# A change to a kernel

A Trainium2 kernel in raw Bass. Each change is traced through the code before it is run; then its result is given, and at the end why.

## The inputs

From the reference program:

~~~python
kernel_name = 'mk_hybrid_d1_jaxref_r8_64bb93'
~~~

The reference program's inputs, by name, type and shape:

~~~text
L0_attn_a_x: float32 [8, 512, 128]
L0_attn_a_Wq: float32 [128, 128]
L0_attn_a_Wk: float32 [128, 128]
L0_attn_a_Wv: float32 [128, 128]
L0_attn_a_Wb: float32 [16, 128]
L0_attn_a_Wo: float32 [128, 128]
L0_attn_a_conv_q: float32 [128, 4]
L0_attn_a_conv_k: float32 [128, 4]
L0_attn_a_conv_v: float32 [128, 4]
L0_attn_a_o_norm_w: float32 [8]
L0_attn_b_Wq: float32 [128, 128]
L0_attn_b_Wk: float32 [128, 128]
L0_attn_b_Wv: float32 [128, 128]
L0_attn_b_Wo: float32 [128, 128]
L0_attn_b_bo: float32 [128]
L0_ffn_Wg: float32 [128, 8]
L0_ffn_W1: float32 [8, 128, 256]
L0_ffn_W2: float32 [8, 256, 128]
~~~

## The kernel

This version passes the check below. Parts that the changes do not touch are left out, as marked.

~~~python
from contextlib import ExitStack
import concourse.bass as bass
from concourse import mybir
F32 = mybir.dt.float32
F32R = mybir.dt.float32r
I32 = mybir.dt.int32
ALU = mybir.AluOpType
ACT = mybir.ActivationFunctionType
AX_X = mybir.AxisListType.X
B, L, D = 8, 512, 128
H, HD = 16, 8
KC = 4
# ... lines 13 to 20 left out
O_GROUPS = ((0, 6), (6, 12), (12, NB))
# ... lines 22 to 30 left out
TILE = 128
ROOM = [NT * len(group) + TILE for group in GROUPS]
TILES = [2 * NT * len(group) // TILE + E for group in GROUPS]
FIRST_TILE = [sum(TILES[:g]) for g in range(len(GROUPS) + 1)]
# ... lines 35 to 48 left out
def build(nc, d, out):
    with ExitStack() as ctx:
# ... lines 51 to 54 left out
        ident = sb("ident", [128, 128])
        ones_block = sb("ones_block", [128, 128])
# ... lines 57 to 59 left out
        wqkv = sb("wqkv", [128, 3, D])
        wtap_h = sb("wtap_h", [128, 3 * KC + 1, D], F32R)
        wtap_l = sb("wtap_l", [128, 3 * KC + 1, D], F32R)
# ... lines 63 to 87 left out
        xnT_h = sb("xnT_h", [128, B, KC - 1 + CH], F32R)
        xnT_l = sb("xnT_l", [128, B, KC - 1 + CH], F32R)
# ... lines 90 to 105 left out
        wtap = prod_mem[:, 0:(3 * KC + 1) * D].rearrange("p (k f) -> p k f", f=D)
# ... lines 107 to 111 left out
        group_size = max(end - first for first, end in O_GROUPS)
# ... lines 113 to 148 left out
        x_b = sb("x_b", [128, J, D])
# ... lines 150 to 174 left out
        before = sb("before", [128, 128])
# ... lines 176 to 187 left out
        def slot(r):
            return GROUPS[GROUP_OF[r]].index(r)
        weight_mem = wqkv[:].rearrange("p k d -> p (k d)")
# ... lines 191 to 200 left out
        sizes = [("sel_shift", SLOTS * 2 * J * E), ("row_shift", SLOTS * 2 * J), ("past", E * STEPS), ("starts", E * E),
                 ("started", MOST_TILES * E), ("tile_row", MOST_TILES), ("tile_table", len(GROUPS) * MOST_TILES * 2),
                 ("pad_at", len(GROUPS) * E), ("tiles", 2 * E), ("first", MOST_TILES), ("expert", MOST_TILES),
# ... lines 204 to 233 left out
        TB, QB, KB, MB, XB, ZB, YB = 0, 1, 2, 3, 4, 5, 7
        staged_at = [[bank[:, at, HD * CH // 2 * part:HD * CH // 2 * (part + 1)] for at in (TB, YB)] for part in range(2)]
# ... lines 236 to 253 left out
        xnT_rest, taps_scaled, prep_loaded = sem("xnT_rest"), sem("taps_scaled"), sem("prep_loaded")
        taps_high, taps_low, w1_split = sem("taps_high"), sem("taps_low"), sem("w1_split")
        taps_loaded = [sem(f"taps_loaded_{z}") for z in "kvq"]
        k_squared, k_norms, k_norm_max = sem("k_squared"), sem("k_norms"), sem("k_norm_max")
        k_norm_log, k_norm_ready = sem("k_norm_log"), sem("k_norm_ready")
        projected, sig_exp, sig_log = sem("projected"), sem("sig_exp"), sem("sig_log")
        sig_ready, beta_exp, beta_log = sem("sig_ready"), sem("beta_exp"), sem("beta_log")
        beta_ready, silu_ready = sem("beta_ready"), sem("silu_ready")
        squared, norms, norm_max = sem("squared"), sem("norms"), sem("norm_max")
        norm_log, norm_ready, qk_ready = sem("norm_log"), sem("norm_ready"), sem("qk_ready")
# ... lines 264 to 280 left out
        added, odd_added, mixed = sem("added"), sem("odd_added"), sem("mixed")
        x2_stored, last_stored, kept = sem("x2_stored"), sem("last_stored"), sem("kept")
        xb_loaded, qk_projected, phi_low = sem("xb_loaded"), sem("qk_projected"), sem("phi_low")
        phi_exp, phi_ready, v_projected = sem("phi_exp"), sem("phi_ready"), sem("v_projected")
        v_ready, qbd_ready = sem("v_ready"), sem("qbd_ready")
        k_transposed, ktok_ready, scores = sem("k_transposed"), sem("ktok_ready"), sem("scores")
        att_ready, numer, lin_part = sem("att_ready"), sem("numer"), sem("lin_part")
        lin_ready = sem("lin_ready")
        state_parts, state_masked, state_ready = sem("state_parts"), sem("state_masked"), sem("state_ready")
        lin_transposed, linT_ready, lin_projected = sem("lin_transposed"), sem("linT_ready"), sem("lin_projected")
        x3_ready = sem("x3_ready")
        psum_inv = sem("psum_inv")
        selected, positioned, rows_ready, route_part = sem("selected"), sem("positioned"), sem("rows_ready"), sem("route_part")
        tabled, padded, combined = sem("tabled"), sem("padded"), sem("combined")
        mid_stored, out_stored = sem("mid_stored"), sem("out_stored")
        scattered = [sem(f"scattered_{k}") for k in range(2)]
        gathered = [sem(f"gathered_{k}") for k in range(2)]
        tile_loaded = [sem(f"tile_loaded_{k}") for k in range(BUFFERS)]
        tile_stored = [sem(f"tile_stored_{k}") for k in range(len(ys))]
# ... lines 300 to 305 stand in the diff
                   (state_mask[:], d["state_mask"]), (head_mask[:], d["head_mask"]), (wqk_b[:], d["wqk_b"]),
                   (wv_b[:], d["wv_b"]), (wo_b[:], d["wo_b"]), (bo_rows[:], d["bo_rows"])]
        POOL_ALL = 10
        HALF = CH // 2
        FIRST = [i * (BS - 1) - i * (i - 1) // 2 for i in range(BS)]
        PRE_OPS = 2 + (BS - 1) + 2 * (BS - 1)
        GROUP_OPS = BS + 4
        NG = len(O_GROUPS)
        ROUTE_OPS = 10
        CONSTS, SELECT_OPS, TABLE_OPS = 6 + 2 * len(GROUPS), 8, 20
        PAIRS_OF = FIRST_TILE[-1] // 2
        logits_at = bank[:, MB, 0:J * E].rearrange("p (j e) -> p j e", j=J)
        place_at = bank[:, MB, 3 * J * E:4 * J * E].rearrange("p (j e) -> p j e", j=J)
        count_at = bank[:, MB, 4 * J * E:4 * J * E + E]
        def numer_bank(c, j):
            return TB if j % 2 == 0 else MB if c else XB
        def dense_route(n):
            return DENSE[n]
        def dense_below(r):
            return len([k for k in DENSE if k < r])
        def same_parity(r):
            return len([k for k in SPARSE if k < r and k % 2 == r % 2])
        def scaled_even(n):
            return EV * (n - NCH + 2)
        block = ctx.enter_context(nc.Block())
        @block.sync
        def _(sp):
            def load_x(c):
                taken = held(sp, J * c)
                sp.wait_ge(go, 1)
                if due(taken):
                    sp.wait_ge(xn_ready, taken)
                sp.dma_start(x_in[:].rearrange("p j d -> p (j d)"), d["x"][c]).then_inc(x_loaded, 16)
            def first_x(c):
                sp.wait_ge(xn_ready, J)
                sp.dma_start(x_in[:].rearrange("p j d -> p (j d)"), d["x"][c]).then_inc(x_loaded, 16)
# ... lines 342 to 352 stand in the diff
                store_qkv(c, 2, v_stored)
            def beta_out(c):
                sp.wait_ge(beta_ready, c + 1)
                sp.dma_start(s_beta[c].rearrange("b h t -> h b t"),
                             beta_T[:].rearrange("h (b t) -> h b t", b=B)).then_inc(beta_stored, 16)
            def k_in(c):
                sp.wait_ge(k_stored, 16 * (c + 1))
                if c:
                    sp.wait_ge(staged, 6 * c)
                    sp.wait_ge(qk_products, 2 * c)
                sp.dma_start(pin[:, 0].rearrange("p d t -> p (d t)"),
                             s_qkv[c, 1].rearrange("b (h d) t -> (b h) (d t)", h=H)).then_inc(k_loaded, 16)
            def v_in(c):
                sp.wait_ge(v_stored, 16 * (c + 1))
                if c:
                    sp.wait_ge(pre, PRE_OPS * (c - 1) + BS + 1)
                sp.dma_start(pin[:, 1].rearrange("p d t -> p (d t)"),
                             s_qkv[c, 2].rearrange("b (h d) t -> (b h) (d t)", h=H)).then_inc(v_loaded, 16)
            def beta_in(c):
                sp.wait_ge(beta_stored, 16 * (c + 1))
                if c:
                    sp.wait_ge(pre, PRE_OPS * (c - 1) + BS + 1)
                sp.dma_start(beta_p[:], s_beta[c].rearrange("b h t -> (b h) t")).then_inc(beta_loaded, 16)
# ... lines 376 to 407 left out
                load_xr(c)
            def store_mid(c):
                this = held(sp, EV * (c + 1))
                sp.wait_ge(go, 1)
                sp.wait_ge(odd_added, this)
                sp.dma_start(s_x[c], x_odd[:].rearrange("p j d -> p (j d)")).then_inc(x2_stored, 16)
            def load_mid(c):
                last, stored = held(sp, c), held(sp, 16 * (c + 1))
                sp.wait_ge(go, 1)
                if c < N1:
                    sp.wait_ge(x2_stored, stored)
                if due(last):
                    sp.wait_ge(kept, last)
                    sp.wait_ge(xn_ready, J * (NCH + c))
                if c >= N1:
                    sp.wait_ge(mid_stored, 16 * (NCH - N1))
                sp.dma_start(x_b[:].rearrange("p j d -> p (j d)"), s_x[c]).then_inc(xb_loaded, 16)
            def store_out(n, half):
                part = slice(J // 2 * half, J // 2 * (half + 1))
# ... lines 427 to 458 stand in the diff
                k_in(i + 1)
                if i >= 3:
                    store_mid(i - 3)
                if i:
                    heads_store(o)
                    heads_load(o)
                    load_xr(o)
                q_in(i + 1)
                if prep:
                    v_out(i + 2)
                    beta_out(i + 2)
                    v_in(i + 2)
                    beta_in(i + 2)
                    k_out(i + 2)
                    q_out(i + 2)
                if far:
                    load_x(i + 4)
            store_mid(NCH - 4)
            heads_out(NCH - 2)
# ... lines 478 to 490 left out
            def tile_load(p):
                g = sum(2 * p >= first for first in FIRST_TILE[1:])
# ... lines 493 to 519 left out
            def tile_store(p):
                g = sum(2 * p >= first for first in FIRST_TILE[1:])
                first = TILE * (2 * p - FIRST_TILE[g])
                sp.wait_ge(tile_out, p + 1)
                sp.dma_start(s_ys[g][first:first + 2 * TILE].rearrange("(h p) d -> p h d", h=2),
                             ys[p % len(ys)].rearrange("p (h d) -> p h d", h=2)).then_inc(tile_stored[p % len(ys)], 16)
            def store_sparse(r):
                sp.wait_ge(combined, 2 * (SPARSE.index(r) + 1))
# ... lines 528 to 671 left out
        def _(pool):
            nc.gpsimd.memset(one_col[:], 1.0).then_inc(go, 1)
            nc.gpsimd.memset(xnT_h[:, :, 0:KC - 1].bitcast(F32), 0.0).then_inc(pool_ready, 1)
            nc.gpsimd.memset(xnT_l[:, :, 0:KC - 1].bitcast(F32), 0.0).then_inc(pool_ready, 1)
# ... lines 676 to 735 left out
            def delta_outputs(c, g):
                first, end = O_GROUPS[g]
                n, at = slice(first, end), GROUP_OPS * (NG * c + g)
                oq = oq_mem[:, oq_size * (g % 2):oq_size * (g % 2) + (end - first) * BS * HD * (HD + 1)].rearrange(
                    "p (n j m d) -> p n j m d", j=BS, m=HD, d=HD + 1)
                later = later_u[:, :, 0:end - first]
# ... lines 742 to 750 left out
                for j in range(BS):
                    s_at = hist[:, first + (j > 0):end + (j > 0), :, :, BS]
# ... lines 753 to 797 left out
            def lin_keep(c):
                pool.wait_ge(xb_loaded, 16 * (c + 2))
                if c:
                    pool.wait_ge(x3_ready, c)
                tt(x_keep[:], x_b[:], bc(bo_rows[:], 1, J), ALU.add).then_inc(kept, 1)
            def scatter(r):
                k, g = SPARSE.index(r), GROUP_OF[r]
# ... lines 805 to 812 left out
            def gather(r):
                k, g = SPARSE.index(r), GROUP_OF[r]
# ... lines 815 to 852 left out
        def _(act):
# ... lines 854 to 873 left out
            def xn_centre(c):
                act.wait_ge(x_loaded, 16 * c)
                act.wait_ge(xn_transposed, c)
                norm_centre(x_in, xn, neg_mean, c - 2, mean_ready, xn_centred)
# ... lines 878 to 881 left out
            def prep_xn(c):
                xn_centre(c)
                xn_rstd(c)
                xn_scale(c)
            def first_lin_centre():
                act.wait_ge(xb_loaded, 16 * 2)
                act.wait_ge(xn_transposed, NCH)
                norm_centre(x_b, xn, neg_mean, NCH - 2, mean_ready, xn_centred)
# ... lines 890 to 903 left out
            def delta_stage(c, late):
# ... lines 905 to 907 left out
                else:
                    act.wait_ge(pre, PRE_OPS * (c + 1))
                    act.wait_ge(taps_low, len(TAPS))
# ... lines 911 to 919 left out
            def prep_xnT(c, first=False, tb=KB):
                act.wait_ge(xn_transposed, c + 1)
                if due(4 * c):
                    act.wait_ge(projected, 4 * c)
                if not first:
                    for x in (xnT_h, xnT_l):
                        nc.scalar.copy(x[:, :, 0:KC - 1], x[:, :, CH:CH + KC - 1]).then_inc(halo_kept, 1)
                    act.wait_ge(halo_kept, 2 * c)
                nc.scalar.copy(xnT_h[:, :, KC - 1:], bank[:, tb, :].rearrange("p (b t) -> p b t", b=B)
                               ).then_inc(xnT_ready, 1)
            def prep_sigmoid(c, z):
                src = bank[:, (QB, KB, QB)[z], :]
                act.wait_ge(projected, 4 * c + z + 1)
                nc.scalar.activation(sig[:, z], src, ACT.Exp, scale=-1.0).then_inc(sig_exp, 1)
                act.wait_ge(sig_exp, 3 * c + z + 1)
                nc.scalar.activation(sig[:, z], sig[:, z], ACT.Ln, bias=one_col[:]).then_inc(sig_log, 1)
                act.wait_ge(sig_log, 3 * c + z + 1)
                nc.scalar.activation(sig[:, z], sig[:, z], ACT.Exp, scale=-1.0).then_inc(sig_ready, 1)
            def prep_beta(c):
                act.wait_ge(projected, 4 * c + 4)
# ... lines 940 to 946 left out
            def prep_square(c):
                act.wait_ge(silu_ready, 3 * c + 2)
# ... lines 949 to 1011 left out
            def moe_scale(n, e, wide=True, first=False):
# ... lines 1013 to 1015 left out
                if e % 2 == 0:
                    if due(EV * n + e // 2):
                        act.wait_ge(added, EV * n + e // 2)
                    if first:
# ... lines 1020 to 1035 left out
            def step1(i, prep=True, out=True, moe=True, tail=True, ahead=True, far=True, dense=True):
# ... lines 1037 to 1046 left out
                if prep:
                    prep_xnT(c)
                if moe:
                    moe_expert(n, 2)
                if far:
                    xn_centre(c + 1)
# ... lines 1053 to 1123 left out
            def lin_ktok(c, half):
# ... lines 1125 to 1129 left out
                nc.scalar.copy(k_tok[:, 4 * half:4 * half + 4], bank[:, (YB, TB)[half], :].rearrange(
# ... lines 1131 to 1140 left out
                nc.scalar.copy(xsT[p % 2], bank[:, ZB + p % 2, 0:2 * TILE]).then_inc(tile_xT, 1)
            def tile_relu(p):
                act.wait_ge(tile_z, p + 1)
                if p >= 2:
                    act.wait_ge(tile_y, p - 1)
                nc.scalar.activation(hid_tile[p % 2], bank[:, ZB + p % 2, :], ACT.Relu).then_inc(tile_hid, 1)
            def tile_take(p):
                act.wait_ge(tile_y, p + 1)
                if p >= len(ys):
                    act.wait_ge(tile_stored[p % len(ys)], 16 * (p // len(ys)))
                nc.scalar.copy(ys[p % len(ys)], bank[:, XB, 0:2 * D]).then_inc(tile_out, 1)
            def first_rstd(c):
                act.wait_ge(mv_ready, J * (c + 1))
                if c:
                    act.wait_ge(xn_ready, J * c)
                nc.scalar.activation(rstd[:], mv[:, :, 1], ACT.Ln, bias=eps_ln[:]).then_inc(rstd_log, 1)
                act.wait_ge(rstd_log, c + 1)
                nc.scalar.activation(rstd[:], rstd[:], ACT.Exp, scale=-0.5).then_inc(rstd_ready, 1)
            def taps_round(g):
                act.wait_ge(taps_scaled, g + 1)
# ... lines 1161 to 1186 stand in the diff
                act.wait_ge((norms, k_norms)[z], c + 1)
                nc.scalar.activation(rqk[:, z], at, ACT.Relu, bias=neg_l2[:]).then_inc((norm_max, k_norm_max)[z], 1)
                act.wait_ge((norm_max, k_norm_max)[z], c + 1)
                nc.scalar.activation(rqk[:, z], rqk[:, z], ACT.Ln, bias=eps_l2[:]).then_inc((norm_log, k_norm_log)[z], 1)
                act.wait_ge((norm_log, k_norm_log)[z], c + 1)
                nc.scalar.activation(at, rqk[:, z], ACT.Exp, scale=-0.5).then_inc((norm_ready, k_norm_ready)[z], 1)
            def w1_round():
                act.wait_ge(w_loaded, 16 * len(WEIGHTS))
                nc.scalar.copy(w1_h[:], w1).then_inc(w1_split, 1)
            nc.scalar.preload_act_table_set("natural_log_exp_and_others")
            act.wait_ge(go, 1)
            act.wait_ge(pool_ready, POOL_ALL)
# ... lines 1199 to 1225 stand in the diff
            xn_scale(2)
            step1(0, out=False, moe=False)
            step1(1, moe=False)
            step1(2, tail=False)
            with act.Fori(3, NCH - 3) as i:
                step1(i)
            step1(NCH - 3, far=False)
            step1(NCH - 2, prep=False, far=False)
            step1(NCH - 1, prep=False, ahead=False, far=False, dense=False)
            moe_scale(5, 7, wide=False)
            lin_xT(0)
            lin_exp(0)
            lin_v(0)
            lin_heads(0, 0)
            lin_ktok(0, 0)
            lin_heads(0, 1)
            out_square(7)
            lin_ktok(0, 1)
            out_norm(7)
# ... lines 1245 to 1511 left out
        def _(pe):
            def prep_transpose(c, tb=KB):
# ... lines 1514 to 1516 left out
                if tb == KB:
                    pe.wait_ge(qk_ready, 2 * c)
                for j in range(J):
                    last = nc.tensor.transpose(bank[:, tb, 128 * j:128 * j + 128], xn[:, j], ident[:])
# ... lines 1521 to 1527 left out
            def prep_project(c, z):
# ... lines 1529 to 1531 left out
                if z < 2:
                    if due(c):
                        pe.wait_ge(qk_ready, 2 * c)
                else:
                    pe.wait_ge(silu_ready, 3 * c + 1)
                split_matmul(bank[:, (QB, KB, QB)[z], :],
                             [(KC * z + k, slice(k, k + CH)) for k in range(KC)]).then_inc(projected, 1)
            def prep_beta(c):
                pe.wait_ge(silu_ready, 3 * c + 2)
                split_matmul(bank[:, KB, :], [(3 * KC, slice(KC - 1, KC - 1 + CH))]).then_inc(projected, 1)
            def prep_norms(c):
                pe.wait_ge(squared, c + 1)
                pe.wait_ge(silu_ready, 3 * c + 3)
                pe.wait_ge(beta_exp, c + 1)
                for z in range(2):
                    last = nc.tensor.matmul(bank[:, QB + z, :], ones_block[:], sq[:, z], start=True, stop=True)
                last.then_inc(norms, 1)
            def out_norms(c):
# ... lines 1550 to 1556 left out
                nc.tensor.matmul(bank[:, MB, :], ones_block[:], osq[:], start=True, stop=True).then_inc(o_norms, 1)
# ... lines 1558 to 1563 left out
            def moe_transpose(n):
                pe.wait_ge(xf_ready, J * (n + 1))
                for j in range(J):
                    last = nc.tensor.transpose(bank[:, MB, 128 * j:128 * j + 128], (xf_at[n % 2] if isinstance(n, int) and n >= SPARSE[0] else xf)[:, j], ident[:])
# ... lines 1568 to 1589 left out
            def moe_down(n, e, wide=True, first=False):
                pe.wait_ge(hid_ready, FC * (E * n + e + 1))
                if e % 2 == 0 and wide and not first:
# ... lines 1593 to 1598 left out
                elif first:
# ... lines 1600 to 1608 left out
            def moe_expert(n, e, wide=True, first=False):
                moe_up(n, e)
                if e >= 1:
                    moe_down(n, e - 1, wide, first and e <= 2)
            def lin_turn(c):
# ... lines 1614 to 1616 left out
                else:
                    pe.wait_ge(qk_ready, 2 * NCH)
                for j in range(J):
                    last = nc.tensor.transpose(bank[:, YB if c else KB, 128 * j:128 * j + 128], xn[:, j], ident[:])
                last.then_inc(xn_transposed, 1)
            def lin_project(c):
# ... lines 1623 to 1625 left out
                else:
                    pe.wait_ge(qk_ready, 2 * NCH)
# ... lines 1628 to 1658 left out
                    moe_up(n, 5)
                    moe_down(n, 4, wide=False)
                    moe_up(n, 6)
                if out:
                    moe_transpose(o)
                if moe:
                    moe_down(n, 5, wide=False)
                    moe_up(n, 7)
                if prep:
                    prep_beta(c)
                if moe:
                    moe_down(n, 6, wide=False)
                if out:
                    moe_route(o, split=dense)
                if prep:
                    prep_norms(c)
                if moe:
                    moe_down(n, 7, wide=False)
            def first_project(c, name):
# ... lines 1678 to 1685 stand in the diff
                    pe.wait_ge(silu_ready, 2)
                terms = [(3 * KC, slice(KC - 1, KC - 1 + CH))] if name == "beta" else [
# ... lines 1688 to 1711 stand in the diff
            step1(0, out=False, moe=False)
            step1(1, moe=False)
            step1(2)
            with pe.Fori(3, NCH - 2) as i:
                step1(i)
            step1(NCH - 2, prep=False)
            step1(NCH - 1, prep=False, dense=False)
            def lin_values(c):
                pe.wait_ge(xnT_ready, NCH + c + 1)
                if c == 0:
                    pe.wait_ge(step, 4 * NB * NCH)
                for b in range(B):
                    for par in range(2):
                        last = nc.tensor.matmul(bank[64 * par:64 * par + 64, YB, 64 * b:64 * b + 64],
                                                xbT[:, CH * b:CH * b + CH], wv_b[:, par], start=True, stop=True)
                last.then_inc(v_projected, 1)
            def lin_ktok(c, half):
                pe.wait_ge(phi_ready, 3 * (c + 1))
                if half == 0:
# ... lines 1731 to 1735 left out
                for q in range(4):
                    last = nc.tensor.transpose(bank[:, (YB, TB)[half], 128 * q:128 * q + 128],
                                               phi_k[:, 4 * half + q].rearrange("p r t -> p (r t)"), ident[:])
# ... lines 1739 to 1787 left out
            def lin_state(c, k):
# ... lines 1789 to 1792 left out
                for b in range(4 * k, 4 * k + 4):
                    at = HALF_STATE * (b % 4)
                    for r in range(2):
                        rows = slice(64 * r, 64 * r + 64)
                        last = nc.tensor.matmul(bank[rows, TB, at:at + HALF_STATE], k_tok[:, b, rows],
# ... lines 1798 to 1800 left out
            def lin_transpose(c):
# ... lines 1802 to 1804 left out
                for j in range(J):
                    last = nc.tensor.transpose(bank[:, MB, 128 * j:128 * j + 128], lin[:, j], ident[:])
# ... lines 1807 to 1813 left out
            def place(r):
                k, g = SPARSE.index(r), GROUP_OF[r]
# ... lines 1816 to 1829 left out
            def tile_turn(p):
# ... lines 1831 to 1835 left out
                for h in range(2):
                    last = nc.tensor.transpose(bank[:, ZB + p % 2, TILE * h:TILE * (h + 1)], xs[2 * (p % BUFFERS) + h], ident[:])
                last.then_inc(tile_turned, 1)
            def tile_up(p):
# ... lines 1840 to 1847 left out
                g = sum(2 * p >= first for first in FIRST_TILE[1:])
# ... lines 1849 to 2241 left out
        def _(dve):
# ... lines 2243 to 2254 left out
            def prep_xnT_rest(c, tb=KB):
                dve.wait_ge(xnT_ready, c + 1)
                tt(xnT_l[:, :, KC - 1:], bank[:, tb, :].rearrange("p (b t) -> p b t", b=B),
                   xnT_h[:, :, KC - 1:].bitcast(F32), ALU.subtract).then_inc(xnT_rest, 1)
            def prep_silu(c, z):
                dve.wait_ge(sig_ready, 3 * c + z + 1)
                if due(16 * c):
                    dve.wait_ge((q_stored, k_stored, v_stored)[z], 16 * c)
                tt(qkv[:, z], bank[:, (QB, KB, QB)[z], :], sig[:, z], ALU.mult).then_inc(silu_ready, 1)
            def prep_qk(c):
                dve.wait_ge(norm_ready, c + 1)
                tt(qkv[:, 1], qkv[:, 1], bank[:, KB, :], ALU.mult).then_inc(qk_ready, 1)
                stt(qkv[:, 0], qkv[:, 0], QSCALE, bank[:, QB, :], ALU.mult, ALU.mult).then_inc(qk_ready, 1)
            def delta_take(c, first=False):
                if first:
# ... lines 2270 to 2275 left out
            def delta_products(c, n, first=False):
                for g, (begin, _) in enumerate(O_GROUPS):
                    if g and n == begin - 1 and not first:
# ... lines 2279 to 2300 left out
            def delta_kdot(c):
                dve.wait_ge(pre, PRE_OPS * c + BS)
                red(kdot[:], kk[:].rearrange("p d k n -> p k n d"), AX_X, ALU.add).then_inc(kdot_ready, 1)
# ... lines 2304 to 2308 left out
            def delta_sum(c, g):
                first, end = O_GROUPS[g]
# ... lines 2311 to 2315 left out
                red(o_p[:, :, BS * first:BS * end].rearrange("p m t -> p t m"),
                    oq_mem[:, oq_size * (g % 2):oq_size * (g % 2) + (end - first) * BS * HD * (HD + 1)].rearrange(
# ... lines 2318 to 2418 left out
                for j in range(J):
                    last = stt(x2[:, j], bank[:, y_bank(e, True), 128 * j:128 * j + 128], gate_now[:, j, e:e + 1],
                               x2[:, j] if e else rows_at[dense_route(n)][:, j], ALU.mult, ALU.add)
                    if e == E - 1 and j == J // 2 - 1:
                        last.then_inc(mixed, 1)
                last.then_inc(mixed, 1)
            def first_stats(c, src):
                dve.wait_ge((x_loaded, xb_loaded)[c], 16)
                if c:
                    dve.wait_ge(rstd_log, c)
                stats(src, bn6, mv, bn_done, mv_ready, c)
            def first_xn(c, src):
                dve.wait_ge(rstd_ready, c + 1)
                if c:
                    dve.wait_ge(xn_transposed, c)
                for j in range(J):
                    normed(xn, src, mv, rstd, j, xn_ready)
            def taps_scale(g):
                z = (1, 2, 0)[g]
# ... lines 2438 to 2451 stand in the diff
            def first_k(c):
                dve.wait_ge(k_norm_ready, c + 1)
                tt(qkv[:, 1], qkv[:, 1], bank[:, FIRST_BANKS[c]["k"], :], ALU.mult).then_inc(qk_ready, 1)
            def first_q(c):
                dve.wait_ge(norm_ready, c + 1)
                stt(qkv[:, 0], qkv[:, 0], QSCALE, bank[:, FIRST_BANKS[c]["q"], :], ALU.mult, ALU.mult).then_inc(qk_ready, 1)
            def w1_rest():
                dve.wait_ge(w1_split, 1)
                tt(w1_l[:], w1, w1_h[:].bitcast(F32), ALU.subtract).then_inc(w1_split, 1)
            def out_weights():
                dve.wait_ge(w_loaded, 16 * len(WEIGHTS))
                ts(wo_n[:], wo_a[:], onorm[:], None, ALU.mult).then_inc(w1_split, 1)
            by_step = wv[:].rearrange("p f (n j) -> p f j n", j=BS)
            k_step = pin[:, 0].rearrange("p d (n j) -> p d j n", j=BS)
            def first_keys():
                dve.wait_ge(k_loaded, 16)
                dve.wait_ge(beta_loaded, 16)
                tt(wv[:, 0:HD], pin[:, 0], bc(beta_p[:], 1, HD), ALU.mult).then_inc(pre, 1)
                dve.wait_ge(pre, 1)
                for i in range(BS - 1):
                    tt(kk[:, :, FIRST[i]:FIRST[i + 1]], by_step[:, 0:HD, i + 1:], bc(k_step[:, :, i], 2, BS - 1 - i),
                       ALU.mult).then_inc(pre, 1)
                dve.wait_ge(v_loaded, 16)
                tt(wv[:, HD:2 * HD], pin[:, 1], bc(beta_p[:], 1, HD), ALU.mult).then_inc(pre, 1)
            def first_solve():
                base = 2 + BS - 1
                dve.wait_ge(kdot_ready, 1)
                for i in range(BS - 1):
                    part = wv_part[:, :, 0:BS - 1 - i]
                    dve.wait_ge(pre, base + 2 * i)
                    tt(part, bc(by_step[:, :, i], 2, BS - 1 - i), bc(kdot[:, FIRST[i]:FIRST[i + 1]], 1, 2 * HD), ALU.mult
                       ).then_inc(pre, 1)
                    dve.wait_ge(pre, base + 2 * i + 1)
                    tt(by_step[:, :, i + 1:], by_step[:, :, i + 1:], part, ALU.subtract).then_inc(pre, 1)
            dve.wait_ge(pool_ready, POOL_ALL)
            def between(i, blk, gap, prep, out, moe, ahead, dense):
# ... lines 2488 to 2492 left out
                elif at == (1, 3):
                    if prep:
                        prep_xnT_rest(c)
# ... lines 2496 to 2501 left out
                elif at == (5, 0):
                    if ahead:
                        delta_kdot(i + 1)
# ... lines 2505 to 2549 left out
                elif at == (15, 1):
                    if out and dense:
                        moe_pick_sum(o, close=True)
                elif at == (15, 2):
                    if out and dense:
                        moe_pick_inverse(o)
                elif at == (15, 3):
                    if prep:
                        prep_qk(c)
                    if out and dense:
                        moe_weights(o, close=True)
            def step1(i, prep=True, out=True, moe=True, ahead=True, first=False, dense=True):
                delta_take(i, first)
                for blk in range(NB):
                    delta_products(i, blk, first)
                    between(i, blk, 0, prep, out, moe, ahead, dense)
                    delta_u(i, blk)
                    between(i, blk, 1, prep, out, moe, ahead, dense)
                    delta_outer(i, blk)
                    between(i, blk, 2, prep, out, moe, ahead, dense)
# ... lines 2570 to 2600 stand in the diff
            step1(2)
            with dve.Fori(3, NCH - 2) as i:
                step1(i)
            step1(NCH - 2, prep=False)
            step1(NCH - 1, prep=False, ahead=False, dense=False)
            def lin_pre(c):
                dve.wait_ge(xb_loaded, 16 * (c + 2))
                stats(x_b, bn6, mv, bn_done, mv_ready, c + 1)
            def lin_xn(c):
                dve.wait_ge(rstd_ready, NCH + c + 1)
                dve.wait_ge(xn_transposed, NCH + c)
                for j in range(J):
                    normed(xn, x_b, mv, rstd, j, xn_ready)
            def lin_phi_low(c):
                dve.wait_ge(qk_projected, c + 1)
                ts(phi_min[:], bank[:, QB:QB + 2, :], 0.0, None, ALU.min).then_inc(phi_low, 1)
            def lin_phi(c):
                dve.wait_ge(phi_exp, c + 1)
                if c:
                    dve.wait_ge(numer, J * c)
# ... lines 2621 to 2646 left out
            def lin_state(c, k):
                dve.wait_ge(state_parts, 2 * c + k + 1)
                for r in range(2):
                    rows = slice(64 * r, 64 * r + 64)
                    tt(dstate[rows, 4 * k:4 * k + 4].rearrange("p b h e -> p b (h e)"),
                       bank[rows, TB, 0:4 * HALF_STATE].rearrange("p (b f) -> p b f", b=4),
# ... lines 2653 to 2668 left out
            def select(n):
                k, ranks = SPARSE.index(n), routing(True)[0]
# ... lines 2671 to 2683 left out
            def rows(n):
                k = SPARSE.index(n)
# ... lines 2686 to 2692 left out
            def gates(n):
                k = SPARSE.index(n)
# ... lines 2695 to 2705 left out
            def table(g):
                one, many, base = slice(0, 1), TILES[g], TABLE_OPS * g
                steps = ROOM[g] // TILE - 1
                first, expert, offset = [low[name][one, 0:many] for name in ("first", "expert", "offset")]
                counts, number = low["counts"], tile_number[one, 0:many]
                dve.wait_ge(positioned, SPARSE.index(GROUPS[g][-1]) + 1)
# ... lines 2712 to 2731 left out
                red(first, started[:, 0:many], AX_X, ALU.max).then_inc(tabled, 1)
                dve.wait_ge(tabled, base + 13)
                tt(offset, number, first, ALU.subtract).then_inc(tabled, 1)
# ... lines 2735 to 2739 left out
            def back(g):
                k, count = SPARSE.index(GROUPS[g][0]), len(GROUPS[g])
# ... lines 2742 to 2751 left out
            def combine(n):
                k, x = SPARSE.index(n), rows_at[n]
# ... lines 2754 to 2955 left out
def kernel(**inputs):
# ... lines 2957 to 2967 left out
    arrays = {
        "x": rows(a("attn_a_x")),
        "wqkv": np.stack([a("attn_a_Wq").T, a("attn_a_Wk").T, a("attn_a_Wv").T], axis=1),
        "conv": np.broadcast_to(convs[None], (128, 3, KC, D)).reshape(128, 3 * KC, D),
        "wbeta": np.pad(a("attn_a_Wb").T, ((0, 0), (0, D - H))),
# ... lines 2973 to 2981 left out
        "ident": np.eye(128, dtype=f),
        "ones_block": (p[:, None] // HD == p[None] // HD).astype(f),
# ... lines 2984 to 2997 left out
~~~

## The check

Each version is built for the chip and then run in the instruction-level simulator with its race detector on. The run must end, and the outputs must be finite and agree with the reference within bounds. A version can fail by a data race, a semaphore race, a deadlock, NaN or inf, wrong values, a read of memory that it has not written, or a refusal by the build. The simulator fills memory that was never written with NaN and refuses most reads of bytes that still belong to an earlier tile.

## Change 1, to the kernel above

~~~diff
--- before.py
+++ after.py
@@ -300,6 +300,7 @@
         tile_turned, tile_xT, tile_z = sem("tile_turned"), sem("tile_xT"), sem("tile_z")
         tile_hid, tile_y, tile_out = sem("tile_hid"), sem("tile_y"), sem("tile_out")
         TAPS = [slice(KC, 2 * KC), slice(2 * KC, 3 * KC + 1), slice(0, KC)]
+        FIRST_NTH = {(0, 0): 1, (0, 1): 2, (1, 0): 3, (0, 2): 4, (1, 1): 5, (1, 2): 6}
         FIRST_BANKS = [dict(k=KB, v=ZB, beta=XB, q=QB), dict(k=MB, v=ZB + 1, beta=XB, q=ZB)]
         WEIGHTS = [(w1, d["w1"]), (wo_a[:], d["wo_a"]), (onorm[:], d["onorm"]), (wg[:], d["wg"]),
                    (w2[:], d["w2"]), (causal[:], d["causal"]),
@@ -342,11 +343,11 @@
             def store_qkv(c, z, stored):
                 sp.dma_start(s_qkv[c, z].rearrange("b p t -> p b t"),
                              qkv[:, z, :].rearrange("p (b t) -> p b t", b=B)).then_inc(stored, 16)
-            def q_out(c):
-                sp.wait_ge(qk_ready, 2 * (c + 1))
+            def q_out(c, first=False):
+                sp.wait_ge(qk_ready, 3 if first else 2 * (c + 1))
                 store_qkv(c, 0, q_stored)
-            def k_out(c):
-                sp.wait_ge(qk_ready, 2 * c + 1)
+            def k_out(c, first=False):
+                sp.wait_ge(qk_ready, 2 if first else 2 * c + 1)
                 store_qkv(c, 1, k_stored)
             def v_out(c, first=False):
                 sp.wait_ge(silu_ready, 3 * c + (2 if first else 3))
@@ -427,32 +428,32 @@
                 sp.wait_ge(mixed, MIXES * (n - N1) + E + half)
                 sp.dma_start(out[dense_route(n) - NCH][:, D * part.start:D * part.stop], x2[:, part].rearrange("p j d -> p (j d)")
                              ).then_inc(last_stored, 16)
+            load_x(0)
             sp.dma_start(wtap[:, KC:2 * KC], d["conv"][:, KC:2 * KC]).then_inc(taps_loaded[0], 16)
-            load_x(0)
+            sp.dma_start(wqkv[:], d["wqkv"]).then_inc(taps_loaded[0], 16)
+            sp.dma_start(ident[:], d["ident"]).then_inc(prep_loaded, 16)
+            sp.dma_start(wtap[:, 3 * KC], d["wbeta"]).then_inc(taps_loaded[1], 16)
+            sp.dma_start(wtap[:, 2 * KC:3 * KC], d["conv"][:, 2 * KC:3 * KC]).then_inc(taps_loaded[1], 16)
+            sp.dma_start(x_b[:].rearrange("p j d -> p (j d)"), d["x"][1]).then_inc(xb_loaded, 16)
+            sp.dma_start(ones_block[:], d["ones_block"]).then_inc(taps_loaded[2], 16)
             sp.dma_start(wtap[:, 0:KC], d["conv"][:, 0:KC]).then_inc(taps_loaded[2], 16)
-            sp.dma_start(x_b[:].rearrange("p j d -> p (j d)"), d["x"][1]).then_inc(xb_loaded, 16)
-            sp.dma_start(ident[:], d["ident"]).then_inc(prep_loaded, 16)
-            sp.dma_start(wqkv[:], d["wqkv"]).then_inc(taps_loaded[0], 16)
-            sp.dma_start(wtap[:, 2 * KC:3 * KC], d["conv"][:, 2 * KC:3 * KC]).then_inc(taps_loaded[1], 16)
-            sp.dma_start(wtap[:, 3 * KC], d["wbeta"]).then_inc(taps_loaded[1], 16)
-            sp.dma_start(ones_block[:], d["ones_block"]).then_inc(prep_loaded, 16)
             for dst, src in WEIGHTS:
                 sp.dma_start(dst, src).then_inc(w_loaded, 16)
+            first_x(2)
+            k_out(0)
+            beta_out(0)
+            k_in(0)
+            beta_in(0)
             v_out(0, first=True)
-            beta_out(0)
-            first_x(2)
             v_in(0)
-            beta_in(0)
-            k_out(0)
-            k_in(0)
-            q_out(0)
+            k_out(1, first=True)
+            q_out(0, first=True)
             q_in(0)
+            beta_out(1)
+            beta_in(1)
             v_out(1, first=True)
-            beta_out(1)
-            k_out(1)
+            v_in(1)
             q_out(1)
-            v_in(1)
-            beta_in(1)
             load_x(3)
             for i in range(NCH - 1):
                 prep, far, o = i + 2 < NCH, i + 4 < NCH, i - 1
@@ -1161,26 +1162,28 @@
                 nc.scalar.copy(wtap_h[:, TAPS[g]], wtap[:, TAPS[g]]).then_inc(taps_high, 1)
             def first_sigmoid(c, r):
                 z, name = ((1, "k"), (2, "v"), (0, "q"))[r]
-                act.wait_ge(projected, 4 * c + (1, 2, 4)[r])
+                act.wait_ge(projected, 4 * c + (1, 3, 4)[r])
                 if c:
                     act.wait_ge(*((k_norms, c), (silu_ready, 2), (norms, c))[r])
                 nc.scalar.activation(sig[:, z], bank[:, FIRST_BANKS[c][name], :], ACT.Exp, scale=-1.0).then_inc(sig_exp, 1)
-                act.wait_ge(sig_exp, 3 * c + r + 1)
+                act.wait_ge(sig_exp, FIRST_NTH[c, r])
                 nc.scalar.activation(sig[:, z], sig[:, z], ACT.Ln, bias=one_col[:]).then_inc(sig_log, 1)
-                act.wait_ge(sig_log, 3 * c + r + 1)
+                act.wait_ge(sig_log, FIRST_NTH[c, r])
                 nc.scalar.activation(sig[:, z], sig[:, z], ACT.Exp, scale=-1.0).then_inc(sig_ready, 1)
             def first_beta(c):
-                act.wait_ge(projected, 4 * c + 3)
+                act.wait_ge(projected, 4 * c + 2)
                 if c:
                     act.wait_ge(beta_stored, 16)
                 nc.scalar.activation(beta_T[:], bank[0:H, FIRST_BANKS[c]["beta"], :], ACT.Exp, scale=-1.0
                                      ).then_inc(beta_exp, 1)
+            def first_beta_log(c):
                 act.wait_ge(beta_exp, c + 1)
                 nc.scalar.activation(beta_T[:], beta_T[:], ACT.Ln, bias=one_col[0:H]).then_inc(beta_log, 1)
+            def first_beta_end(c):
                 act.wait_ge(beta_log, c + 1)
                 nc.scalar.activation(beta_T[:], beta_T[:], ACT.Exp, scale=-1.0).then_inc(beta_ready, 1)
             def first_square(c, z):
-                act.wait_ge(silu_ready, 3 * c + (3, 1)[z])
+                act.wait_ge(silu_ready, FIRST_NTH[c, (2, 0)[z]])
                 nc.scalar.activation(sig[:, z], qkv[:, z], ACT.Square).then_inc((squared, k_squared)[z], 1)
             def first_norm(c, z):
                 at = bank[:, FIRST_BANKS[c]["qk"[z]], :]
@@ -1199,27 +1202,31 @@
             first_rstd(0)
             taps_round(0)
             prep_xnT(0, first=True, tb=TB)
+            taps_round(1)
             first_rstd(1)
-            taps_round(1)
             taps_round(2)
             first_sigmoid(0, 0)
+            first_beta(0)
+            first_square(0, 1)
+            first_beta_log(0)
+            first_norm(0, 1)
+            first_beta_end(0)
+            prep_xnT(1, tb=TB)
             first_sigmoid(0, 1)
-            first_square(0, 1)
-            first_beta(0)
-            prep_xnT(1, tb=TB)
-            first_norm(0, 1)
             w1_round()
+            first_sigmoid(1, 0)
             first_sigmoid(0, 2)
-            first_sigmoid(1, 0)
+            first_square(1, 1)
+            xn_centre(2)
+            first_norm(1, 1)
             first_square(0, 0)
-            xn_centre(2)
+            first_beta(1)
+            first_beta_log(1)
             first_norm(0, 0)
+            first_beta_end(1)
             first_sigmoid(1, 1)
             first_sigmoid(1, 2)
             first_square(1, 0)
-            first_square(1, 1)
-            first_beta(1)
-            first_norm(1, 1)
             first_norm(1, 0)
             xn_rstd(2)
             delta_stage(0, False)
@@ -1678,8 +1685,8 @@
                 if name == "k":
                     pe.wait_ge(xnT_ready, c + 1)
                     pe.wait_ge(xnT_rest, c + 1)
-                if c == 0 and name != "beta":
-                    pe.wait_ge(taps_low, "kvq".index(name) + 1)
+                if c == 0:
+                    pe.wait_ge(taps_low, dict(k=1, beta=2, v=2, q=3)[name])
                 if c and name == "beta":
                     pe.wait_ge(beta_exp, c)
                 if c and name == "q":
@@ -1688,24 +1695,26 @@
                     (KC * "qkv".index(name) + k, slice(k, k + CH)) for k in range(KC)]
                 split_matmul(bank[:, FIRST_BANKS[c][name], :], terms).then_inc(projected, 1)
             def first_norms(c, z):
+                if c == 0:
+                    pe.wait_ge(taps_loaded[2], 16 * 2)
                 pe.wait_ge((squared, k_squared)[z], c + 1)
                 nc.tensor.matmul(bank[:, FIRST_BANKS[c]["qk"[z]], :], ones_block[:], sig[:, z], start=True, stop=True
                                  ).then_inc((norms, k_norms)[z], 1)
-            pe.wait_ge(prep_loaded, 16 * 2)
+            pe.wait_ge(prep_loaded, 16)
             pe.wait_ge(pool_ready, POOL_ALL)
             prep_transpose(0, tb=TB)
             first_project(0, "k")
+            first_project(0, "beta")
             first_project(0, "v")
-            first_project(0, "beta")
-            first_project(0, "q")
             prep_transpose(1, tb=TB)
             first_norms(0, 1)
+            first_project(0, "q")
             first_project(1, "k")
+            first_project(1, "beta")
             first_project(1, "v")
-            first_project(1, "beta")
+            first_norms(1, 1)
             first_norms(0, 0)
             first_project(1, "q")
-            first_norms(1, 1)
             first_norms(1, 0)
             pe.wait_ge(w_loaded, 16 * len(WEIGHTS))
             pe.wait_ge(w1_split, 3)
@@ -2438,14 +2447,14 @@
                 rows = slice(KC * z, KC * z + KC)
                 dve.wait_ge(taps_loaded[0], 16 * 2)
                 if g:
-                    dve.wait_ge(taps_loaded[g], 16 * (2, 1)[g - 1])
+                    dve.wait_ge(taps_loaded[g], 16 * 2)
                 tt(wtap[:, rows], bc(wqkv[:, z], 1, KC), wtap[:, rows], ALU.mult).then_inc(taps_scaled, 1)
             def taps_rest(g):
                 dve.wait_ge(taps_high, g + 1)
                 tt(wtap_l[:, TAPS[g]], wtap[:, TAPS[g]], wtap_h[:, TAPS[g]].bitcast(F32), ALU.subtract).then_inc(taps_low, 1)
             def first_silu(c, r):
                 z, name = ((1, "k"), (2, "v"), (0, "q"))[r]
-                dve.wait_ge(sig_ready, 3 * c + r + 1)
+                dve.wait_ge(sig_ready, FIRST_NTH[c, r])
                 if c:
                     dve.wait_ge((k_stored, v_stored, q_stored)[r], 16)
                 tt(qkv[:, z], bank[:, FIRST_BANKS[c][name], :], sig[:, z], ALU.mult).then_inc(silu_ready, 1)
@@ -2570,31 +2579,31 @@
                     delta_state(i, blk)
                     between(i, blk, 3, prep, out, moe, ahead, dense)
             first_stats(0, x_in)
+            taps_scale(0)
             first_xn(0, x_in)
+            taps_rest(0)
+            taps_scale(1)
+            prep_xnT_rest(0, tb=TB)
+            taps_rest(1)
             first_stats(1, x_b)
-            taps_scale(0)
-            taps_rest(0)
-            prep_xnT_rest(0, tb=TB)
-            taps_scale(1)
-            taps_rest(1)
+            taps_scale(2)
             first_xn(1, x_b)
-            taps_scale(2)
+            taps_rest(2)
             first_silu(0, 0)
-            taps_rest(2)
+            first_k(0)
             prep_xnT_rest(1, tb=TB)
             first_silu(0, 1)
-            first_k(0)
-            first_silu(0, 2)
             w1_rest()
-            first_keys()
             out_weights()
             first_silu(1, 0)
+            first_silu(0, 2)
+            first_keys()
+            delta_kdot(0)
+            first_k(1)
+            first_solve()
             first_q(0)
             first_silu(1, 1)
-            delta_kdot(0)
             first_silu(1, 2)
-            first_solve()
-            first_k(1)
             first_q(1)
             step1(0, out=False, moe=False, first=True)
             step1(1, moe=False)
~~~

### Trace

1. The hunks, in order.
   - New table `FIRST_NTH`.
   - SP: `q_out` and `k_out` gain `first` (`qk_ready` 3 and 2). The opening loads and stores are reordered. `ones_block` moves from `prep_loaded` to `taps_loaded[2]`.
   - ACT: new counts in `first_sigmoid`, `first_beta` and `first_square`. Beta is split in three (`beta_T`, `beta_exp`, `beta_log`, `beta_ready`). The opening order is new.
   - PE: taps waits by name, `first_norms` waits for `taps_loaded[2]`, `prep_loaded` drops to 16, the opening order is new.
   - DVE: `taps_scale` waits 32 for each g, `first_silu` uses `FIRST_NTH`, the opening order is new.

2. Does `FIRST_NTH` match both producers? ACT issues sigmoids (0,0),(0,1),(1,0),(0,2),(1,1),(1,2), which is 1..6. DVE issues `first_silu` in the same sequence, so `silu_ready` is 1..6 too. `first_square(0,1)` waits 1, `(1,1)` waits 3, `(0,0)` waits 4, `(1,0)` waits 6: each is the silu that wrote its `qkv[:, z]` and read its `sig[:, z]`. `v_out` waits 2 and 3+2=5, which are (0,1) and (1,1). All agree.

3. `projected` on PE: k0=1, beta0=2, v0=3, q0=4, k1=5, beta1=6, v1=7, q1=8. `4 * c + (1, 3, 4)[r]` gives 1,3,4,5,7,8; beta gives 2 and 6. At c=2 the regular code waits 9 onward, above the opening total of 8.

4. `qk_ready` on DVE: `first_k(0)`=1, `first_k(1)`=2, `first_q(0)`=3, `first_q(1)`=4. `k_out(0)` without the flag waits 1, `k_out(1, first=True)` 2, `q_out(0, first=True)` 3, `q_out(1)` 4. `k_norm_ready` and `norm_ready` are separate semaphores per z and go 1, 2.

5. Loads. `taps_loaded[0]`: the conv k rows and `wqkv`, 32, waited at 32. `[1]`: `wbeta` and the v rows, 32. `[2]`: `ones_block` and the q rows, 32. Only the full sum is waited on, so engine completions of two DMAs in flight, which the Trainium skill's DMA page warns about for partial counts, cannot satisfy it early. `ident` is alone on `prep_loaded`, 16, and PE waits 16. A hidden user waiting 32 there cannot be seen. `ones_block` is first read in `first_norms(0, 1)`, behind `pe.wait_ge(taps_loaded[2], 16 * 2)`.

6. Is beta projected before its taps exist? `TAPS[1]` is 8:13, holding v rows and row 12. `taps_low` 2 is `taps_rest(1)`, behind `taps_high` 2, behind `taps_scaled` 2, behind `taps_loaded[1]` 32. `beta=2` in the new dict waits exactly that; the old code leaned on v going first, and the new line replaces that.

7. Start-up cycle test. DVE: stats 0, scale 0, xn 0 (`rstd_ready` 1), rest 0 (`taps_high` 1), scale 1, xnT_rest 0 (`xnT_ready` 1), rest 1, stats 1, scale 2, xn 1 (`rstd_ready` 2), rest 2. ACT: rstd 0, round 0, xnT 0, round 1 (`taps_scaled` 2), rstd 1 (`mv_ready` 2J), round 2 (`taps_scaled` 3), sigmoid (0,0). Each wait names something earlier in the other list. PE's `prep_transpose(0)` needs `ident` and xn 0, which feed ACT's xnT 0. No cycle.

8. ACT's `prep_xnT(1)` waits `projected` 4. PE reaches q0 after `prep_transpose(1)` (xn 1 is done) and `first_norms(0, 1)`, whose `k_squared` 1 ACT issued earlier. q0 needs `taps_low` 3 from `taps_rest(2)`, ahead of every silu on DVE. DVE's `first_k(0)` needs `first_norm(0, 1)`, which ACT issues before `prep_xnT(1)`. It proceeds.

9. Middle. SP: `first_x(2)`, `k_out(0)`, `beta_out(0)`, `k_in(0)`, `beta_in(0)`, `v_out(0)`, `v_in(0)`, `k_out(1)`. DVE `first_silu(1, 0)` needs `k_stored` 16, given by `k_out(0)`; `first_keys` needs k, beta and v loads, all ahead of `k_out(1)`. `first_k(1)` needs `first_norm(1, 1)`, from `first_square(1, 1)`, from silu count 3, already done. ACT's `xn_centre(2)` needs `x_loaded` 32, early on SP. `first_square(0, 0)` needs count 4, not tied to `first_k(1)`. Free.

10. Last part. `first_q(0)` follows `first_solve`, whose waits are `kdot_ready` 1 and DVE's own `pre`. `first_norm(0, 0)` sits behind `first_beta(1)`: `projected` 6 and `beta_stored` 16, both reachable. SP's `q_out(0)` gets 3, so `first_silu(1, 2)` gets `q_stored` 16. The hidden body of `q_in` keeps its place after `q_out(0)`. `beta_out(1)` gets `beta_ready` 2 from `first_beta_end(1)`; `beta_in(1)` and `v_in(1)` wait `pre` BS+1, reached when `first_keys` has read `beta_p` and `pin[:, 1]` for the last time: 1 + (BS-1) + 1.

11. PSUM reuse. TB: `prep_transpose(1)` follows `first_project(0, "k")`, which waited `xnT_ready` 1 and `xnT_rest` 1, so both readers are finished. XB: beta1 waits `beta_exp` 1. ZB: q1 waits `silu_ready` 2, still silu (0,1), the reader of v0. MB: `first_norms(1, 1)` waits `k_squared` 2, after silu (1,0). KB and QB: the norms wait on squares behind silus 1 and 4. Could another engine share a bank meanwhile? v1 writes bank 6 and touches none of these.

12. SBUF reuse. `sig[:, 1]`: sigmoid (1,0) waits `k_norms` 1. `sig[:, 2]`: (1,1) waits `silu_ready` 2. `sig[:, 0]`: (1,2) waits `norms` 1. `qkv` slices are guarded by the stored semaphores. `beta_T`: `act.wait_ge(beta_stored, 16)` guards `first_beta(1)`; the split log and end retain their waits of c+1, for an in-place chain on one engine. `rqk[:, 1]` at c=1 follows `k_stored` 16, hence `first_k(0)` and `k_norm_ready` 1.

13. `xn`: `xn_centre(2)` waits `xn_transposed` 2, and its `x_in` was loaded after `xn_ready` J. `xnT_h` and `xnT_l`: the halo copies wait `projected` 4; `prep_xnT_rest(1)` waits `xnT_ready` 2 behind them.

14. Do moved ops meet aliases? `wtap` lies in `prod_mem`, and `w1` is a view whose home is not printed. `first_keys` still follows `w1_rest` and all taps, and `out_weights` now precedes it, which only tightens. The weight loads had no wait before either. `w1_split` reaches 3 from ACT then DVE twice.

15. Hand-over to `step1`: six sig counts, eight projected, four `qk_ready`, two each of norms and stored; the regular formulas at c=2 continue from those.

16. Weighing: no printed line leaves an access unordered or a wait unreachable. The riskiest new access is the read of `ones_block` in the earlier `first_norms(0, 1)`, closed by `pe.wait_ge(taps_loaded[2], 16 * 2)`; next is beta ahead of v, closed by `beta=2`. The remaining doubt is unseen aliases and hidden waits. The forecast is a pass.

Verdict before the run: it passes the check (chance of passing: 88 in 100).

### Result

The version passed the check.

## Why change 1 passed

A near version deadlocked:

~~~text
DeadlockException: Deadlock detected!
simulate(): machine quiescent with 36 timeline(s) still parked — deadlock:
  core 0 I-11473: parked on SemWait { wait: SyncWait { sync_type: semaphore, id: 121, ant_name: Some("taps_high"), wait_mode: sem_ge_imm, wait_value: Some(2), wait_reg: None }, receive_overhead_ns: 7 }
  core 0 I-2664: parked on SemWait { wait: SyncWait { sync_type: semaphore, id: 150, ant_name: Some("q_loaded"), wait_mode: sem_ge_imm, wait_value: Some(16), wait_reg: None }, receive_overhead_ns: 8 }
[cut]
~~~

From that version to this one:

~~~diff
--- before.py
+++ after.py
@@ -301,4 +301,5 @@
         tile_hid, tile_y, tile_out = sem("tile_hid"), sem("tile_y"), sem("tile_out")
         TAPS = [slice(KC, 2 * KC), slice(2 * KC, 3 * KC + 1), slice(0, KC)]
+        FIRST_NTH = {(0, 0): 1, (0, 1): 2, (1, 0): 3, (0, 2): 4, (1, 1): 5, (1, 2): 6}
         FIRST_BANKS = [dict(k=KB, v=ZB, beta=XB, q=QB), dict(k=MB, v=ZB + 1, beta=XB, q=ZB)]
         WEIGHTS = [(w1, d["w1"]), (wo_a[:], d["wo_a"]), (onorm[:], d["onorm"]), (wg[:], d["wg"]),
@@ -451,5 +452,5 @@
             beta_out(1)
             beta_in(1)
-            v_out(1)
+            v_out(1, first=True)
             v_in(1)
             q_out(1)
@@ -1166,7 +1167,7 @@
                     act.wait_ge(*((k_norms, c), (silu_ready, 2), (norms, c))[r])
                 nc.scalar.activation(sig[:, z], bank[:, FIRST_BANKS[c][name], :], ACT.Exp, scale=-1.0).then_inc(sig_exp, 1)
-                act.wait_ge(sig_exp, 3 * c + r + 1)
+                act.wait_ge(sig_exp, FIRST_NTH[c, r])
                 nc.scalar.activation(sig[:, z], sig[:, z], ACT.Ln, bias=one_col[:]).then_inc(sig_log, 1)
-                act.wait_ge(sig_log, 3 * c + r + 1)
+                act.wait_ge(sig_log, FIRST_NTH[c, r])
                 nc.scalar.activation(sig[:, z], sig[:, z], ACT.Exp, scale=-1.0).then_inc(sig_ready, 1)
             def first_beta(c):
@@ -1183,5 +1184,5 @@
                 nc.scalar.activation(beta_T[:], beta_T[:], ACT.Exp, scale=-1.0).then_inc(beta_ready, 1)
             def first_square(c, z):
-                act.wait_ge(silu_ready, 3 * c + (3, 1)[z])
+                act.wait_ge(silu_ready, FIRST_NTH[c, (2, 0)[z]])
                 nc.scalar.activation(sig[:, z], qkv[:, z], ACT.Square).then_inc((squared, k_squared)[z], 1)
             def first_norm(c, z):
@@ -1202,6 +1203,6 @@
             taps_round(0)
             prep_xnT(0, first=True, tb=TB)
+            taps_round(1)
             first_rstd(1)
-            taps_round(1)
             taps_round(2)
             first_sigmoid(0, 0)
@@ -2454,5 +2455,5 @@
             def first_silu(c, r):
                 z, name = ((1, "k"), (2, "v"), (0, "q"))[r]
-                dve.wait_ge(sig_ready, 3 * c + r + 1)
+                dve.wait_ge(sig_ready, FIRST_NTH[c, r])
                 if c:
                     dve.wait_ge((k_stored, v_stored, q_stored)[r], 16)
~~~

The most fragile place is the opening handshake between ACT and DVE over the taps and the second statistics. DVE now runs `taps_rest(1)` before `first_stats(1, x_b)`. `taps_rest(1)` waits for `taps_high` 2, which only `taps_round(1)` on ACT supplies. `first_rstd(1)` on ACT waits for `mv_ready` J * 2, which only `first_stats(1, x_b)` supplies. The order `taps_round(1)` then `first_rstd(1)` lets ACT give the count before it needs the statistics.

The near version had `first_rstd(1)` first. ACT then waited for statistics that DVE had not reached, and DVE stood at `dve.wait_ge(taps_high, g + 1)` with g = 1. The message shows this wait: I-11473 parked on `taps_high` with value 2. The parked `q_loaded` 16 is likely downstream, since `q_in(0)` cannot be reached while the opening is stuck.

The passing kernel before the change also had `first_rstd(1)` ahead of `taps_round(1)`. It was protected because its DVE ran `first_stats(1, x_b)` before `taps_scale(0)` and all three taps rests. The rule comes from the code: each engine's program blocks at an unmet wait, so two programs must not each hold back the increment that the other needs.

The trace in hindsight. The forecast was right. Step 7 decided it: it lists "round 1 (`taps_scaled` 2), rstd 1 (`mv_ready` 2J)" on ACT against "rest 1, stats 1" on DVE, the pair that the near version's order closes into a cycle. Step 3 is false in "At c=2 the regular code waits 9 onward": `prep_xnT(2)` waits for `projected` 4 * 2 = 8. The opening total of 8 meets it after all opening projections, so nothing breaks. Step 14 leaned on unprinted aliases of `w1` and on the weight loads having had no wait before; steps 5 and 10 left hidden users of `prep_loaded` and the body of `q_in` open. The pass settles these for the simulator only; a chip run is not run.

To carry over. When the opening sequences of two engines are reordered together, write both lists side by side and check that every increment one engine waits for is issued before the other engine's wait that depends on it. A moved statistics or rest step can turn an order that was harmless on the other engine into a cycle.
